# A change to a kernel

A Trainium2 kernel in Tile for eight cores. Each change is traced through the code before it is run; then its result is given, and at the end why.

## The inputs

From the reference program:

~~~python
kernel_name = 'mk_cond_resid_d1_seqx_r2_f8b336'
_drawn_inputs = setup_float32
def setup_float32(seed: int=0):
    np.random.seed(seed)
    _w = jnp.asarray
    def _rec_inputs():
        import jax
        import jax.numpy as jnp
        _rk = jax.random.key(0)
        x = -0.000125 + 0.9999 * jax.random.normal(jax.random.fold_in(_rk, 1), (4, 1024, 1024), jnp.float32)
        _lenS = 1024 - jax.random.randint(jax.random.fold_in(_rk, 7), (4,), 0, max(1, 1024 // 4) + 1, jnp.int32)
        _lenS2 = 1024 - jax.random.randint(jax.random.fold_in(_rk, 8), (4,), 0, max(1, 1024 // 4) + 1, jnp.int32)
        cond_2048 = 7.82532e-05 + 0.0100527 * jax.random.normal(jax.random.fold_in(_rk, 11), (4, 1024), jnp.float32)
        return (x, cond_2048)
    x, cond_2048 = _rec_inputs()
    def _L0_cond_setup():
        import jax, jax.numpy as jnp
        import numpy as np
        NUM_BLOCKS = 8
        NUM_LAYERS = 4
        EPS = 1e-06
        key = jax.random.key(0)
        ks = jax.random.split(key, 6)
        B, S, H = (4, 2048, 1024)
        inputs = jax.random.normal(ks[0], (B, S, H), dtype=jnp.float32)
        query_vectors = jax.random.normal(ks[1], (NUM_LAYERS, H), dtype=jnp.float32) * 0.01
        lim = float(np.sqrt(6.0 / (H + H)))
        Wk = jax.random.uniform(ks[2], (H, H), minval=-lim, maxval=lim, dtype=jnp.float32)
        Wo = jax.random.uniform(ks[3], (H, H), minval=-lim, maxval=lim, dtype=jnp.float32)
        rms_weight = jnp.ones((H,), dtype=jnp.float32)
        ln_gamma = jnp.ones((H,), dtype=jnp.float32)
        ln_beta = jnp.zeros((H,), dtype=jnp.float32)
        return {'inputs': inputs, 'layer_idx': 1, 'rms_weight': rms_weight, 'query_vectors': query_vectors, 'Wk': Wk, 'Wo': Wo, 'ln_gamma': ln_gamma, 'ln_beta': ln_beta}
    _L0_cond_all = _L0_cond_setup()
    _L0_cond_in = {k: v for k, v in _L0_cond_all.items() if k in ('rms_weight', 'Wk', 'Wo', 'ln_gamma', 'ln_beta')}
    del _L0_cond_all
    return {'x': x, 'cond_2048': cond_2048, 'L0_cond_rms_weight': _L0_cond_in['rms_weight'], 'L0_cond_Wk': _L0_cond_in['Wk'], 'L0_cond_Wo': _L0_cond_in['Wo'], 'L0_cond_ln_gamma': _L0_cond_in['ln_gamma'], 'L0_cond_ln_beta': _L0_cond_in['ln_beta']}
def setup_float32(seed=0):
    import zlib
    import numpy as np
    out = dict(_drawn_inputs(seed))
    spreads = {'L0_cond_rms_weight': (1.0, 0.6),
     'L0_cond_ln_gamma': (1.0, 0.2),
     'L0_cond_ln_beta': (0.0, 0.1)}
    factors = {}
    for name, (base, spread) in spreads.items():
        noise = np.random.default_rng([zlib.crc32(name.encode()), seed]).standard_normal(out[name].shape)
        drawn = base * np.exp(spread * noise) if base else spread * noise
        out[name] = jnp.asarray(drawn.astype(out[name].dtype))
    for name, factor in factors.items():
        out[name] = (out[name] * factor).astype(out[name].dtype)
    return out
def setup_inputs():
    return {k: jnp.asarray(v).astype(jnp.bfloat16) for k, v in setup_float32(0).items()}
~~~

## The kernel

This version passes the check below.

~~~python
from concourse import mybir, bass
from concourse.libnrt import ArmIdentity
from concourse.masks import make_identity
from concourse.kernels.custom_comms.operand import get_peer_info
AX8 = ("core_a", "core_b", "hbm")
BF = mybir.dt.bfloat16
F32 = mybir.dt.float32
ACT = mybir.ActivationFunctionType
ALU = mybir.AluOpType
AXL = mybir.AxisListType
POOL = mybir.EngineType.Pool
SP = mybir.EngineType.SP
H = 1024
R8 = 8
CH = 8
def input_shard_spec():
    return {
        "x": (None, AX8, None),
        "cond_2048": (None, AX8),
        "L0_cond_rms_weight": (AX8,),
        "L0_cond_Wk": (AX8, None),
        "L0_cond_Wo": (AX8, None),
    }
def kernel(tc, ins, outs):
    nc = tc.nc
    x, out = ins["x"], outs[0]
    phys = {ArmIdentity(k, n=128).logical: ArmIdentity(k, n=128).pa for k in range(128)}
    groups = [[0], [1], [2, 3]]
    HALF = [slice(0, 512), slice(512, 1024)]
    def send_mask(info):
        mask = info.peer_dma_mask
        return mask
    def after(inst, dep):
        tc.add_manual_dep(
            inst.ins, dep.ins.name,
            mybir.DependencyInfo(mybir.DependencyClass.Sync, mybir.DependencyReason.DATA),
            reason="keep the DMA engines free for the exchange",
        )
    with (
        tc.sbuf_pool(name="sb", bufs=1) as sb,
        tc.tile_pool(name="ps", bufs=1, space=bass.MemoryType.PSUM) as ps,
        tc.tile_pool(name="ps_s", bufs=2, space=bass.MemoryType.PSUM) as ps_s,
        tc.manual_schedule(),
    ):
        xs = [sb.tile([128, H], BF, name=f"x{b}") for b in range(4)]
        wk = [sb.tile([128, 512], BF, name=f"wk{h}") for h in range(2)]
        wo = [sb.tile([128, 512], BF, name=f"wo{h}") for h in range(2)]
        rq = sb.tile([128, 2], BF, name="rq")
        gam = sb.tile([128, H], BF, name="gam")
        grow = sb.tile([1, H], BF, name="grow")
        bet = sb.tile([128, H], BF, name="bet")
        nc.sync.dma_start(out=xs[0][:], in_=x[0])
        for h in range(2):
            nc.sync.dma_start(out=wk[h][:], in_=ins["L0_cond_Wk"][:, HALF[h]])
        nc.sync.dma_start(out=rq[:, 0:1], in_=ins["L0_cond_rms_weight"][:].unsqueeze(1))
        nc.sync.dma_start(out=rq[:, 1:2], in_=ins["cond_2048"][1].unsqueeze(1))
        for h in range(2):
            nc.sync.dma_start(out=wo[h][:], in_=ins["L0_cond_Wo"][:, HALF[h]])
        nc.sync.dma_start(out=grow[:], in_=ins["L0_cond_ln_gamma"][:].unsqueeze(0))
        nc.scalar.preload_act_table_set("natural_log_exp_and_others")
        zero = sb.tile([128, 512], BF, name="zero")
        nc.vector.memset(zero[:], 0.0)
        ones_c = sb.tile([128, 1], BF, name="ones_c")
        nc.vector.memset(ones_c[:], 1.0)
        inv_h = sb.tile([128, 24], BF, name="inv_h")
        nc.vector.memset(inv_h[:], 1.0 / H)
        ones_r = sb.tile([32, 128], BF, name="ones_r")
        nc.vector.memset(ones_r[:], 1.0)
        eps = sb.tile([128, 1], F32, name="eps")
        nc.vector.memset(eps[:], 1e-6)
        ident = sb.tile([128, 128], BF, name="ident")
        make_identity(nc, ident[:])
        ident32 = sb.tile([32, 32], F32, name="ident32")
        make_identity(nc, ident32[:])
        def per_group(name, shape, dt):
            return [sb.tile(shape(len(g)), dt, name=f"{name}{i}") for i, g in enumerate(groups)]
        bl = per_group("bl", lambda nb: [128, nb * CH], BF)
        ball = per_group("ball", lambda nb: [128, R8, nb * CH], BF)
        stl = per_group("stl", lambda nb: [128, 16 * nb], BF)
        stall = per_group("stall", lambda nb: [128, R8, 16 * nb], BF)
        pwl = per_group("pwl", lambda nb: [8 * nb, 128], BF)
        pwall = per_group("pwall", lambda nb: [8 * nb, R8, 128], BF)
        res0 = [sb.tile([128, 512], BF, name=f"res0_{h}") for h in range(2)]
        res = [None] + [sb.tile([128, H], BF, name=f"res{b}") for b in range(1, 4)]
        early = (1, 2, 4, 5, 6)
        rcv = [[None] + [sb.tile([128, H], BF, name=f"rcv{b}_{r}") for r in range(1, 8)] for b in range(4)]
        rch = {r: [sb.tile([128, 512], BF, name=f"rch{r}_{h}") for h in range(2)] for r in early}
        xb = [sb.tile([128, H], BF, name=f"xb{b}") for b in range(4)]
        wkT = [sb.tile([128, 4, 128], BF, name=f"wkT{h}") for h in range(2)]
        woT = [sb.tile([128, 4, 128], BF, name=f"woT{h}") for h in range(2)]
        rwq = sb.tile([128, 1], F32, name="rwq")
        warm = ps.tile([128, 512], F32, name="warm", tag="A0")
        for _ in range(5):
            nc.tensor.matmul(warm[:], zero[:, 0:128], zero[:], start=True, stop=True)
        nc.tensor.matmul(warm[:, 0:128], zero[:, 0:128], zero[:, 0:128], start=True, stop=True)
        shared = [t[:] for t in ball + stall + pwall]
        shared += [t[:] for bb in rcv for t in bb[1:]] + [t[:] for rr in rch.values() for t in rr]
        with tc.collective(replica_groups=[list(range(8))], shared_outs=shared, sems=9 + 1 + 2 + 7 * 4 + 5) as cc:
            sem_b, sem_s, sem_p = cc.sems[0:3], cc.sems[3:6], cc.sems[6:9]
            told = cc.sems[9]
            sent = {8: cc.sems[10], 16: cc.sems[11]}
            it = iter(cc.sems[12:])
            sem_t = [[None] + [next(it) for _ in range(7)] for b in range(4)]
            sem_h = {r: next(it) for r in early}
            def bcast(dst, src, sem):
                cc.remote_dma_broadcast_einops(
                    dst[:], src[:], remote_sem=sem, local_sem=told, repeat="R p f -> S p R f")
                if src is not pwl[-1]:
                    told_inc(src)
                cc.wait_inc(sem, 16, acquire=[dst[:]])
            def told_inc(src, block=False):
                cc.wait_inc(
                    told, nc.gpsimd.remote_dma_broadcast_local_sem_inc, acquire_for_writing=[src[:]],
                    block_collective=block)
            def sums_mm(i, pb, which):
                for k in which:
                    for c in range(CH):
                        nc.tensor.matmul(
                            pb[:, k * CH + c: k * CH + c + 1],
                            xs[groups[i][k]][:, c * 128:(c + 1) * 128], ones_c[:], start=True, stop=True)
            def busy(into, count, width):
                for _ in range(count):
                    nc.tensor.matmul(into[:, 512 - width:512], zero[:, 0:128], zero[:, 0:width], start=True, stop=True)
            def transpose(w, h):
                pt = ps.tile([128, 4, 128], BF, name="pt", tag=f"C{h}")
                for c in range(4):
                    nc.tensor.transpose(pt[:, c, :], w[h][:, c * 128:(c + 1) * 128], ident[:])
                return pt
            def bview(i):
                return ball[i][:].rearrange("p r (b c) -> p c (r b)", c=CH)
            def keys_mm(i):
                pk = ps_s.tile([128, 8 * len(groups[i])], F32, name="pk", tag="sm")
                for c in range(CH):
                    nc.tensor.matmul(pk[:], wkT[c // 4][:, c % 4, :], bview(i)[:, c], start=(c == 0), stop=(c == CH - 1))
                return pk
            def key_stats(i, pk):
                n = 8 * len(groups[i])
                if i == 0:
                    kc = sb.tile([128, n], F32, name="kc")
                    op = nc.vector.tensor_copy(out=kc[:], in_=pk[:])
                    nc.vector.tensor_tensor(out=stl[i][:, 0:n], in0=kc[:], in1=kc[:], op=ALU.mult)
                    nc.vector.tensor_scalar(out=stl[i][:, n:2 * n], in0=kc[:], scalar1=rwq[:, 0:1], scalar2=None, op0=ALU.mult)
                else:
                    nc.scalar.activation(out=stl[i][:, 0:n], in_=pk[:], func=ACT.Square)
                    op = nc.scalar.activation(out=stl[i][:, n:2 * n], in_=pk[:], func=ACT.Copy, scale=rwq[:, 0:1])
                bcast(stall[i], stl[i], sem_s[i])
                return op
            def stats_mm(i, idle=0):
                n = 8 * len(groups[i])
                pst = ps_s.tile([128, 512], F32, name="pst", tag="sm")
                busy(pst, idle, 256)
                for r in range(R8):
                    nc.tensor.matmul(pst[0:n, 0:2 * n], inv_h[:, 0:n], stall[i][:, r], start=(r == 0), stop=(r == R8 - 1))
                return pst[0:n, 0:2 * n]
            def pw_mm(i):
                pp = ps_s.tile([8 * len(groups[i]), 128], F32, name="pp", tag="sm")
                for c in range(CH):
                    nc.tensor.matmul(pp[:], bview(i)[:, c], woT[c // 4][:, c % 4, :], start=(c == 0), stop=(c == CH - 1))
                return pp
            def pw_send(i, pp):
                op = nc.scalar.copy(out=pwl[i][:], in_=pp[:])
                bcast(pwall[i], pwl[i], sem_p[i])
                return op
            class Softmax:
                def __init__(self, i):
                    self.i, self.nb = i, len(groups[i])
                    self.n = n = 8 * self.nb
                    nb = self.nb
                    self.lnv = sb.tile([n, n], F32, name=f"lnv{i}")
                    self.rst = sb.tile([n, n], F32, name=f"rst{i}")
                    self.s = sb.tile([n, 8, nb], F32, name=f"s{i}")
                    self.nm = sb.tile([n, nb], F32, name=f"nm{i}")
                    self.e = sb.tile([n, 8, nb], F32, name=f"e{i}")
                    self.ej = sb.tile([n, 8, nb], F32, name=f"ej{i}")
                    self.es = sb.tile([n, nb], F32, name=f"es{i}")
                    self.ed = sb.tile([n, nb], F32, name=f"ed{i}")
                def rstd(self, pst):
                    self.pst = pst
                    nc.scalar.activation(out=self.lnv[:], in_=pst[:, 0:self.n], func=ACT.Ln, bias=eps[0:self.n, 0:1])
                    nc.scalar.activation(out=self.rst[:], in_=self.lnv[:], func=ACT.Exp, scale=-0.5)
                def score(self):
                    nc.vector.tensor_tensor(
                        out=self.s[:].rearrange("n j b -> n (j b)"), in0=self.pst[:, self.n:2 * self.n], in1=self.rst[:],
                        op=ALU.mult)
                def top(self):
                    nc.vector.tensor_reduce(
                        out=self.nm[:], in_=self.s[:].rearrange("n j b -> n b j"), axis=AXL.X, op=ALU.max, negate=True)
                def exp(self, k=0):
                    nc.scalar.activation(
                        out=self.e[:, :, k], in_=self.s[:, :, k], func=ACT.Exp, bias=self.nm[:, k:k + 1],
                        accum_out=self.es[:, k:k + 1])
                def own(self, k=0):
                    idv = ident32[0:self.n, 0:self.n].rearrange("n (j b) -> n j b", b=self.nb)
                    nc.vector.reciprocal(self.es[:, k:k + 1], self.es[:, k:k + 1])
                    nc.vector.scalar_tensor_tensor(
                        out=self.ej[:, :, k], in0=self.e[:, :, k], scalar=1.0, in1=idv[:, :, k],
                        op0=ALU.mult, op1=ALU.mult, accum_out=self.ed[:, k:k + 1])
                def weights(self, k=0):
                    lh = sb.tile([self.n, 128], BF, name=f"lh{self.i}_{k}")
                    nc.vector.tensor_scalar(
                        out=lh[:], in0=ones_r[0:self.n], scalar1=self.ed[:, k:k + 1], scalar2=self.es[:, k:k + 1],
                        op0=ALU.mult, op1=ALU.mult)
                    return lh
            def y_x(b):
                y = [ps.tile([128, 512], F32, name=f"y{h}", tag=f"{'AC'[b % 2]}{h}") for h in range(2)]
                for h in range(2):
                    nc.tensor.matmul(y[h][:], ident[:], xs[b][:, HALF[h]], start=True, stop=False)
                return y
            def bcast_row(row):
                pg = [ps.tile([128, 512], F32, name=f"pg{h}", tag=f"C{h}") for h in range(2)]
                for h in range(2):
                    nc.tensor.matmul(pg[h][:], ones_r[0:1], row[:, HALF[h]], start=True, stop=True)
                return pg
            def xb_add(b):
                nc.vector.tensor_tensor(out=xb[b][:], in0=xs[b][:], in1=bet[:], op=ALU.add)
            def p_mm(i, y, lh):
                pwf = pwall[i][:].rearrange("n r f -> n (r f)")
                for h in range(2):
                    nc.tensor.matmul(y[h][:], lh[:], pwf[:, HALF[h]], start=False, stop=True)
            class Rows:
                def __init__(self, b, y):
                    self.b, self.y = b, y
                    self.mv = sb.tile([128, 2], F32, name=f"mv{b}")
                    self.rs = sb.tile([128, 1], F32, name=f"rs{b}")
                    self.nmr = sb.tile([128, 1], F32, name=f"nmr{b}")
                    self.z = [sb.tile([128, 512], BF, name=f"z{b}_{h}") for h in range(2)]
                    self.dst = [res0[h][:] if b == 0 else res[b][:, HALF[h]] for h in range(2)]
                def stats(self):
                    bn = sb.tile([128, 2, 6], F32, name=f"bn{self.b}")
                    for h in range(2):
                        nc.vector.bn_stats(out=bn[:, h], in_=self.y[h][:])
                    nc.vector.bn_aggr(out=self.mv[:], in_=bn[:].rearrange("p a b -> p (a b)"))
                def rstd(self):
                    lv = sb.tile([128, 1], F32, name=f"lv{self.b}")
                    nc.scalar.activation(out=lv[:], in_=self.mv[:, 1:2], func=ACT.Ln, bias=eps[:, 0:1])
                    nc.scalar.activation(out=self.rs[:], in_=lv[:], func=ACT.Exp, scale=-0.5)
                def centre(self):
                    nc.vector.scalar_tensor_tensor(
                        out=self.z[0][:], in0=self.y[0][:], scalar=self.mv[:, 0:1], in1=gam[:, HALF[0]],
                        op0=ALU.subtract, op1=ALU.mult)
                def shift(self):
                    nc.vector.tensor_scalar(
                        out=self.nmr[:], in0=self.mv[:, 0:1], scalar1=self.rs[:, 0:1], scalar2=-1.0,
                        op0=ALU.mult, op1=ALU.mult)
                def first(self):
                    nc.vector.scalar_tensor_tensor(
                        out=self.dst[0], in0=self.z[0][:], scalar=self.rs[:, 0:1], in1=xb[self.b][:, HALF[0]],
                        op0=ALU.mult, op1=ALU.add)
                def norm(self):
                    nc.scalar.activation(
                        out=self.z[1][:], in_=self.y[1][:], func=ACT.Identity, scale=self.rs[:, 0:1], bias=self.nmr[:, 0:1])
                def gain(self):
                    nc.vector.tensor_tensor(out=self.z[1][:], in0=self.z[1][:], in1=gam[:, HALF[1]], op=ALU.mult)
                def second(self):
                    nc.vector.tensor_tensor(out=self.dst[1], in0=self.z[1][:], in1=xb[self.b][:, HALF[1]], op=ALU.add)
            def send(b, h=0):
                for arm in tc.SwitchCoreId([POOL], n=128):
                    r = arm.logical % 8
                    base = arm.logical - r
                    if r == 0:
                        for s in range(1, 8):
                            inc = send_mask(get_peer_info(phys[base + s], arm.pa)).bit_count()
                            if b == 0 and s in early:
                                cc.wait_inc(sem_h[s] if h else sem_t[0][s], inc, acquire=[rch[s][h][:]])
                            elif b == 0:
                                cc.wait_inc(sem_t[0][s], inc, acquire=[rcv[0][s][:, HALF[h]]])
                            else:
                                cc.wait_inc(sem_t[b][s], inc, acquire=[rcv[b][s][:]])
                        continue
                    info = get_peer_info(arm.pa, phys[base])
                    if b == 0 and r in early:
                        dst, src, sem = rch[r][h][:], res0[h][:], sem_h[r] if h else sem_t[0][r]
                    elif b == 0:
                        dst, src, sem = rcv[0][r][:, HALF[h]], res0[h][:], sem_t[0][r]
                    else:
                        dst, src, sem = rcv[b][r][:], res[b][:], sem_t[b][r]
                    mask = send_mask(info)
                    cc.remote_dma(
                        dst, src, remote_sem=sem, local_sem=sent[mask.bit_count()], pid=info.peer_pid,
                        routing_id=info.peer_routing_id, dma_engine_mask=mask)
                    cc.wait_inc(
                        sent[mask.bit_count()], mask.bit_count(), acquire_for_writing=[src], block_collective=b == 3)
            pb0 = ps_s.tile([128, CH], F32, name="pb", tag="sm")
            sums_mm(0, pb0, [0])
            busy(warm, 1, 128)
            bl0 = nc.vector.tensor_copy(out=bl[0][:], in_=pb0[:])
            bcast(ball[0], bl[0], sem_b[0])
            after(nc.sync.dma_start(out=xs[1][:], in_=x[1]), bl0)
            pt = transpose(wk, 0)
            nc.vector.tensor_copy(out=wkT[0][:], in_=pt[:])
            pt = ps.tile([128, 2, 128], BF, name="pt", tag="C1")
            for c in range(2):
                nc.tensor.transpose(pt[:, c, :], wk[1][:, c * 128:(c + 1) * 128], ident[:])
            nc.scalar.copy(out=wkT[1][:, 0:2], in_=pt[:])
            pt = ps.tile([128, 2, 128], BF, name="pt", tag="B0")
            for c in range(2):
                nc.tensor.transpose(pt[:, c, :], wk[1][:, (c + 2) * 128:(c + 3) * 128], ident[:])
            nc.vector.tensor_copy(out=wkT[1][:, 2:4], in_=pt[:])
            busy(warm, 2, 128)
            nc.vector.scalar_tensor_tensor(
                out=rwq[:], in0=rq[:, 0:1], scalar=float(H), in1=rq[:, 1:2], op0=ALU.mult, op1=ALU.mult)
            pk = keys_mm(0)
            pt0 = transpose(wo, 0)
            pt1 = transpose(wo, 1)
            kq = key_stats(0, pk)
            after(nc.sync.dma_start(out=bet[:], in_=ins["L0_cond_ln_beta"][:].partition_broadcast(128)), kq)
            nc.scalar.copy(out=woT[0][:], in_=pt0[:])
            nc.vector.tensor_copy(out=woT[1][:], in_=pt1[:])
            sm = [Softmax(i) for i in range(3)]
            y = y_x(0)
            pp = pw_mm(0)
            pst = stats_mm(0)
            pwc = pw_send(0, pp)
            for b in (2, 3):
                after(nc.sync.dma_start(out=xs[b][:], in_=x[b]), pwc)
            pb = ps_s.tile([128, CH], F32, name="pb", tag="sm")
            sums_mm(1, pb, [0])
            nc.vector.tensor_copy(out=bl[1][:], in_=pb[:])
            bcast(ball[1], bl[1], sem_b[1])
            pg = bcast_row(grow)
            idle = ps.tile([128, 512], F32, name="idle", tag="B1")
            busy(idle, 1, 384)
            sm[0].rstd(pst)
            sm[0].score()
            sm[0].top()
            sm[0].exp()
            nc.scalar.copy(out=gam[:, HALF[0]], in_=pg[0][:])
            sm[0].own()
            lh = sm[0].weights()
            pk = keys_mm(1)
            busy(idle, 1, 384)
            key_stats(1, pk)
            nc.scalar.copy(out=gam[:, HALF[1]], in_=pg[1][:])
            p_mm(0, y, lh)
            xb_add(0)
            rows = Rows(0, y)
            rows.stats()
            y = y_x(1)
            pst = stats_mm(1)
            pp = pw_mm(1)
            sm[1].rstd(pst)
            rows.rstd()
            pb = ps_s.tile([128, 2 * CH], F32, name="pb", tag="sm")
            sums_mm(2, pb, [0, 1])
            busy(idle, 2, 512)
            pw_send(1, pp)
            nc.scalar.copy(out=bl[2][:], in_=pb[:])
            bcast(ball[2], bl[2], sem_b[2])
            rows.centre()
            sm[1].score()
            rows.shift()
            rows.norm()
            rows.first()
            send(0, 0)
            sm[1].top()
            sm[1].exp()
            rows.gain()
            sm[1].own()
            rows.second()
            lh = sm[1].weights()
            pk = keys_mm(2)
            pp = pw_mm(2)
            p_mm(1, y, lh)
            key_stats(2, pk)
            pw_send(2, pp)
            send(0, 1)
            xb_add(1)
            pst = stats_mm(2)
            y_next = y_x(2)
            sm[2].rstd(pst)
            for b in range(1, 4):
                rows = Rows(b, y)
                rows.stats()
                rows.rstd()
                if b == 1:
                    sm[2].score()
                rows.centre()
                if b == 1:
                    sm[2].top()
                rows.shift()
                rows.norm()
                rows.first()
                if b == 1:
                    sm[2].exp(0)
                    sm[2].exp(1)
                rows.gain()
                if b < 3:
                    y = y_next
                    sm[2].own(b - 1)
                rows.second()
                if b == 3:
                    told_inc(pwl[-1], block=True)
                send(b)
                if b < 3:
                    p_mm(2, y, sm[2].weights(b - 1))
                    xb_add(b + 1)
                    if b == 1:
                        y_next = y_x(3)
        def store(b, r, src, cols=slice(0, H)):
            nc.sync.dma_start(out=out[b, r * 128:(r + 1) * 128, cols], in_=src[:])
        def halves(r):
            return res0 if r == 0 else rch[r]
        order = (1, 2, 4, 5, 6, 3, 7)
        stores = [(0, r, halves(r)[0], HALF[0]) for r in (0, 1, 2, 4)]
        stores += [(0, r, halves(r)[h], HALF[h]) for r, h in ((0, 1), (5, 0), (6, 0))]
        stores += [(0, r, halves(r)[1], HALF[1]) for r in (1, 2, 4, 5, 6)]
        stores += [(0, r, rcv[0][r]) for r in (3, 7)]
        stores += [(b, r, rcv[b][r] if r else res[b]) for b in range(1, 4) for r in (0,) + order]
        for part in (stores[:-4], stores[-4:]):
            for arm in tc.SwitchCoreId([SP], n=128):
                if arm.logical % 8 == 0:
                    for each in part:
                        store(*each)
            if part[-1] is not stores[-1]:
                nc.sync.keepalive_nop([nc.sync.lower_ap(t[:]) for t in ball + stall + pwall + [src for b, r, src, *_ in part if r]])
~~~

## The check

Each version is built for the chip and then run in the instruction-level simulator with its race detector on. The run must end, and the outputs must be finite and agree with the reference within bounds. A version can fail by a data race, a semaphore race, a deadlock, NaN or inf, wrong values, a read of memory that it has not written, or a refusal by the build. The simulator fills memory that was never written with NaN and refuses most reads of bytes that still belong to an earlier tile. Tile gives a tile its slot at its first write; tiles of one tag take their slots in the order in which the code first writes them, while other ready work may be reordered; a deadlock over slots is found when the kernel is built.

## Change 1, to the kernel above

~~~diff
--- before.py
+++ after.py
@@ -16,8 +16,6 @@
 def input_shard_spec():
     return {
         "x": (None, AX8, None),
-        "cond_2048": (None, AX8),
-        "L0_cond_rms_weight": (AX8,),
         "L0_cond_Wk": (AX8, None),
         "L0_cond_Wo": (AX8, None),
     }
@@ -45,17 +43,18 @@
         xs = [sb.tile([128, H], BF, name=f"x{b}") for b in range(4)]
         wk = [sb.tile([128, 512], BF, name=f"wk{h}") for h in range(2)]
         wo = [sb.tile([128, 512], BF, name=f"wo{h}") for h in range(2)]
-        rq = sb.tile([128, 2], BF, name="rq")
+        rq = sb.tile([8, 2, 128], BF, name="rq")
         gam = sb.tile([128, H], BF, name="gam")
         grow = sb.tile([1, H], BF, name="grow")
-        bet = sb.tile([128, H], BF, name="bet")
+        brow = sb.tile([1, H], BF, name="brow")
         nc.sync.dma_start(out=xs[0][:], in_=x[0])
         for h in range(2):
             nc.sync.dma_start(out=wk[h][:], in_=ins["L0_cond_Wk"][:, HALF[h]])
-        nc.sync.dma_start(out=rq[:, 0:1], in_=ins["L0_cond_rms_weight"][:].unsqueeze(1))
-        nc.sync.dma_start(out=rq[:, 1:2], in_=ins["cond_2048"][1].unsqueeze(1))
+        nc.sync.dma_start(out=rq[:, 0], in_=ins["L0_cond_rms_weight"][:].rearrange("(r p) -> r p", p=128))
+        nc.sync.dma_start(out=rq[:, 1], in_=ins["cond_2048"][1].rearrange("(r p) -> r p", p=128))
         for h in range(2):
             nc.sync.dma_start(out=wo[h][:], in_=ins["L0_cond_Wo"][:, HALF[h]])
+        nc.sync.dma_start(out=brow[:], in_=ins["L0_cond_ln_beta"][:].unsqueeze(0))
         nc.sync.dma_start(out=grow[:], in_=ins["L0_cond_ln_gamma"][:].unsqueeze(0))
         nc.scalar.preload_act_table_set("natural_log_exp_and_others")
         zero = sb.tile([128, 512], BF, name="zero")
@@ -83,18 +82,28 @@
         res0 = [sb.tile([128, 512], BF, name=f"res0_{h}") for h in range(2)]
         res = [None] + [sb.tile([128, H], BF, name=f"res{b}") for b in range(1, 4)]
         early = (1, 2, 4, 5, 6)
+        pairs = {(5, 0), (1, 1), (5, 1)}
         rcv = [[None] + [sb.tile([128, H], BF, name=f"rcv{b}_{r}") for r in range(1, 8)] for b in range(4)]
-        rch = {r: [sb.tile([128, 512], BF, name=f"rch{r}_{h}") for h in range(2)] for r in early}
+        rch = {}
+        for h in range(2):
+            for r in early:
+                if (r, h) in pairs:
+                    rcp = sb.tile([128, 2, 512], BF, name=f"rcp{r}_{h}")
+                    rch[r, h], rch[r + 1, h] = rcp[:, 0], rcp[:, 1]
+                    rch[r, h, "pair"] = rcp[:]
+                elif (r, h) not in rch:
+                    rch[r, h] = sb.tile([128, 512], BF, name=f"rch{r}_{h}")[:]
         xb = [sb.tile([128, H], BF, name=f"xb{b}") for b in range(4)]
         wkT = [sb.tile([128, 4, 128], BF, name=f"wkT{h}") for h in range(2)]
         woT = [sb.tile([128, 4, 128], BF, name=f"woT{h}") for h in range(2)]
-        rwq = sb.tile([128, 1], F32, name="rwq")
+        rwq = sb.tile([8, 128], F32, name="rwq")
+        rwqT = sb.tile([128, 8, 16], BF, name="rwqT")
         warm = ps.tile([128, 512], F32, name="warm", tag="A0")
         for _ in range(5):
             nc.tensor.matmul(warm[:], zero[:, 0:128], zero[:], start=True, stop=True)
         nc.tensor.matmul(warm[:, 0:128], zero[:, 0:128], zero[:, 0:128], start=True, stop=True)
         shared = [t[:] for t in ball + stall + pwall]
-        shared += [t[:] for bb in rcv for t in bb[1:]] + [t[:] for rr in rch.values() for t in rr]
+        shared += [t[:] for bb in rcv for t in bb[1:]] + [t for k, t in rch.items() if len(k) == 3 or (k not in pairs and (k[0] - 1, k[1]) not in pairs)]
         with tc.collective(replica_groups=[list(range(8))], shared_outs=shared, sems=9 + 1 + 2 + 7 * 4 + 5) as cc:
             sem_b, sem_s, sem_p = cc.sems[0:3], cc.sems[3:6], cc.sems[6:9]
             told = cc.sems[9]
@@ -136,22 +145,24 @@
             def key_stats(i, pk):
                 n = 8 * len(groups[i])
                 if i == 0:
-                    kc = sb.tile([128, n], F32, name="kc")
-                    op = nc.vector.tensor_copy(out=kc[:], in_=pk[:])
-                    nc.vector.tensor_tensor(out=stl[i][:, 0:n], in0=kc[:], in1=kc[:], op=ALU.mult)
-                    nc.vector.tensor_scalar(out=stl[i][:, n:2 * n], in0=kc[:], scalar1=rwq[:, 0:1], scalar2=None, op0=ALU.mult)
+                    op = nc.vector.tensor_copy(out=stl[i][:, n:2 * n], in_=pk[:])
+                    nc.vector.tensor_tensor(
+                        out=stl[i][:, 0:n], in0=stl[i][:, n:2 * n], in1=stl[i][:, n:2 * n], op=ALU.mult)
                 else:
                     nc.scalar.activation(out=stl[i][:, 0:n], in_=pk[:], func=ACT.Square)
-                    op = nc.scalar.activation(out=stl[i][:, n:2 * n], in_=pk[:], func=ACT.Copy, scale=rwq[:, 0:1])
+                    op = nc.scalar.copy(out=stl[i][:, n:2 * n], in_=pk[:])
                 bcast(stall[i], stl[i], sem_s[i])
                 return op
-            def stats_mm(i, idle=0):
+            def stats_mm(i):
                 n = 8 * len(groups[i])
-                pst = ps_s.tile([128, 512], F32, name="pst", tag="sm")
-                busy(pst, idle, 256)
+                psq = ps_s.tile([128, 512], F32, name="psq", tag="sm")
+                pdot = ps.tile([128, 512], F32, name="pdot", tag="B0")
                 for r in range(R8):
-                    nc.tensor.matmul(pst[0:n, 0:2 * n], inv_h[:, 0:n], stall[i][:, r], start=(r == 0), stop=(r == R8 - 1))
-                return pst[0:n, 0:2 * n]
+                    nc.tensor.matmul(psq[0:n, 0:n], inv_h[:, 0:n], stall[i][:, r, 0:n], start=(r == 0), stop=(r == R8 - 1))
+                for r in range(R8):
+                    nc.tensor.matmul(
+                        pdot[0:n, 0:n], rwqT[:, r, 0:n], stall[i][:, r, n:2 * n], start=(r == 0), stop=(r == R8 - 1))
+                return psq[0:n, 0:n], pdot[0:n, 0:n]
             def pw_mm(i):
                 pp = ps_s.tile([8 * len(groups[i]), 128], F32, name="pp", tag="sm")
                 for c in range(CH):
@@ -176,11 +187,11 @@
                     self.ed = sb.tile([n, nb], F32, name=f"ed{i}")
                 def rstd(self, pst):
                     self.pst = pst
-                    nc.scalar.activation(out=self.lnv[:], in_=pst[:, 0:self.n], func=ACT.Ln, bias=eps[0:self.n, 0:1])
+                    nc.scalar.activation(out=self.lnv[:], in_=pst[0], func=ACT.Ln, bias=eps[0:self.n, 0:1])
                     nc.scalar.activation(out=self.rst[:], in_=self.lnv[:], func=ACT.Exp, scale=-0.5)
                 def score(self):
                     nc.vector.tensor_tensor(
-                        out=self.s[:].rearrange("n j b -> n (j b)"), in0=self.pst[:, self.n:2 * self.n], in1=self.rst[:],
+                        out=self.s[:].rearrange("n j b -> n (j b)"), in0=self.pst[1], in1=self.rst[:],
                         op=ALU.mult)
                 def top(self):
                     nc.vector.tensor_reduce(
@@ -211,8 +222,18 @@
                 for h in range(2):
                     nc.tensor.matmul(pg[h][:], ones_r[0:1], row[:, HALF[h]], start=True, stop=True)
                 return pg
-            def xb_add(b):
-                nc.vector.tensor_tensor(out=xb[b][:], in0=xs[b][:], in1=bet[:], op=ALU.add)
+            def xb_mm(b, tags):
+                pxb = [ps.tile([128, 512], F32, name=f"pxb{h}", tag=tags[h]) for h in range(2)]
+                for h in range(2):
+                    nc.tensor.matmul(pxb[h][:], ident[:], xs[b][:, HALF[h]], start=True, stop=False)
+                    nc.tensor.matmul(pxb[h][:], ones_r[0:1], brow[:, HALF[h]], start=False, stop=True)
+                return pxb
+            def xb_copy(b, pxb):
+                for h in range(2):
+                    if b == 0:
+                        nc.vector.tensor_copy(out=xb[b][:, HALF[h]], in_=pxb[h][:])
+                    else:
+                        nc.scalar.copy(out=xb[b][:, HALF[h]], in_=pxb[h][:])
             def p_mm(i, y, lh):
                 pwf = pwall[i][:].rearrange("n r f -> n (r f)")
                 for h in range(2):
@@ -246,13 +267,13 @@
                     nc.vector.scalar_tensor_tensor(
                         out=self.dst[0], in0=self.z[0][:], scalar=self.rs[:, 0:1], in1=xb[self.b][:, HALF[0]],
                         op0=ALU.mult, op1=ALU.add)
-                def norm(self):
+                def norm(self, h=1):
                     nc.scalar.activation(
-                        out=self.z[1][:], in_=self.y[1][:], func=ACT.Identity, scale=self.rs[:, 0:1], bias=self.nmr[:, 0:1])
-                def gain(self):
-                    nc.vector.tensor_tensor(out=self.z[1][:], in0=self.z[1][:], in1=gam[:, HALF[1]], op=ALU.mult)
-                def second(self):
-                    nc.vector.tensor_tensor(out=self.dst[1], in0=self.z[1][:], in1=xb[self.b][:, HALF[1]], op=ALU.add)
+                        out=self.z[h][:], in_=self.y[h][:], func=ACT.Identity, scale=self.rs[:, 0:1], bias=self.nmr[:, 0:1])
+                def gain(self, h=1):
+                    nc.vector.tensor_tensor(out=self.z[h][:], in0=self.z[h][:], in1=gam[:, HALF[h]], op=ALU.mult)
+                def second(self, h=1):
+                    nc.vector.tensor_tensor(out=self.dst[h], in0=self.z[h][:], in1=xb[self.b][:, HALF[h]], op=ALU.add)
             def send(b, h=0):
                 for arm in tc.SwitchCoreId([POOL], n=128):
                     r = arm.logical % 8
@@ -261,7 +282,7 @@
                         for s in range(1, 8):
                             inc = send_mask(get_peer_info(phys[base + s], arm.pa)).bit_count()
                             if b == 0 and s in early:
-                                cc.wait_inc(sem_h[s] if h else sem_t[0][s], inc, acquire=[rch[s][h][:]])
+                                cc.wait_inc(sem_h[s] if h else sem_t[0][s], inc, acquire=[rch[s, h]])
                             elif b == 0:
                                 cc.wait_inc(sem_t[0][s], inc, acquire=[rcv[0][s][:, HALF[h]]])
                             else:
@@ -269,7 +290,7 @@
                         continue
                     info = get_peer_info(arm.pa, phys[base])
                     if b == 0 and r in early:
-                        dst, src, sem = rch[r][h][:], res0[h][:], sem_h[r] if h else sem_t[0][r]
+                        dst, src, sem = rch[r, h], res0[h][:], sem_h[r] if h else sem_t[0][r]
                     elif b == 0:
                         dst, src, sem = rcv[0][r][:, HALF[h]], res0[h][:], sem_t[0][r]
                     else:
@@ -297,19 +318,22 @@
                 nc.tensor.transpose(pt[:, c, :], wk[1][:, (c + 2) * 128:(c + 3) * 128], ident[:])
             nc.vector.tensor_copy(out=wkT[1][:, 2:4], in_=pt[:])
             busy(warm, 2, 128)
-            nc.vector.scalar_tensor_tensor(
-                out=rwq[:], in0=rq[:, 0:1], scalar=float(H), in1=rq[:, 1:2], op0=ALU.mult, op1=ALU.mult)
             pk = keys_mm(0)
             pt0 = transpose(wo, 0)
             pt1 = transpose(wo, 1)
-            kq = key_stats(0, pk)
-            after(nc.sync.dma_start(out=bet[:], in_=ins["L0_cond_ln_beta"][:].partition_broadcast(128)), kq)
+            key_stats(0, pk)
+            nc.vector.tensor_tensor(out=rwq[:], in0=rq[:, 0], in1=rq[:, 1], op=ALU.mult)
+            prw = ps.tile([128, 8], F32, name="prw", tag="B0")
+            nc.tensor.matmul(prw[:], rwq[:], ident32[0:8, 0:8], start=True, stop=True)
             nc.scalar.copy(out=woT[0][:], in_=pt0[:])
             nc.vector.tensor_copy(out=woT[1][:], in_=pt1[:])
+            nc.vector.tensor_copy(out=rwqT[:], in_=prw[:].unsqueeze(2).to_broadcast([128, 8, 16]))
             sm = [Softmax(i) for i in range(3)]
             y = y_x(0)
             pp = pw_mm(0)
             pst = stats_mm(0)
+            pxb = xb_mm(0, ("B1", "C0"))
+            xb_copy(0, pxb)
             pwc = pw_send(0, pp)
             for b in (2, 3):
                 after(nc.sync.dma_start(out=xs[b][:], in_=x[b]), pwc)
@@ -332,7 +356,6 @@
             key_stats(1, pk)
             nc.scalar.copy(out=gam[:, HALF[1]], in_=pg[1][:])
             p_mm(0, y, lh)
-            xb_add(0)
             rows = Rows(0, y)
             rows.stats()
             y = y_x(1)
@@ -344,14 +367,14 @@
             sums_mm(2, pb, [0, 1])
             busy(idle, 2, 512)
             pw_send(1, pp)
-            nc.scalar.copy(out=bl[2][:], in_=pb[:])
-            bcast(ball[2], bl[2], sem_b[2])
             rows.centre()
             sm[1].score()
             rows.shift()
             rows.norm()
             rows.first()
+            nc.scalar.copy(out=bl[2][:], in_=pb[:])
             send(0, 0)
+            bcast(ball[2], bl[2], sem_b[2])
             sm[1].top()
             sm[1].exp()
             rows.gain()
@@ -364,52 +387,59 @@
             key_stats(2, pk)
             pw_send(2, pp)
             send(0, 1)
-            xb_add(1)
             pst = stats_mm(2)
+            pxb = xb_mm(1, ("B1", "B0"))
             y_next = y_x(2)
             sm[2].rstd(pst)
+            xb_copy(1, pxb)
             for b in range(1, 4):
                 rows = Rows(b, y)
                 rows.stats()
                 rows.rstd()
+                rows.shift()
+                for h in range(2):
+                    rows.norm(h)
                 if b == 1:
                     sm[2].score()
-                rows.centre()
-                if b == 1:
                     sm[2].top()
-                rows.shift()
-                rows.norm()
-                rows.first()
-                if b == 1:
                     sm[2].exp(0)
                     sm[2].exp(1)
-                rows.gain()
+                if b < 3:
+                    pxb = xb_mm(b + 1, ("B1", "B0"))
+                    xb_copy(b + 1, pxb)
+                rows.gain(0)
+                rows.second(0)
                 if b < 3:
                     y = y_next
                     sm[2].own(b - 1)
-                rows.second()
+                rows.gain(1)
+                rows.second(1)
                 if b == 3:
                     told_inc(pwl[-1], block=True)
                 send(b)
                 if b < 3:
                     p_mm(2, y, sm[2].weights(b - 1))
-                    xb_add(b + 1)
                     if b == 1:
                         y_next = y_x(3)
-        def store(b, r, src, cols=slice(0, H)):
-            nc.sync.dma_start(out=out[b, r * 128:(r + 1) * 128, cols], in_=src[:])
-        def halves(r):
-            return res0 if r == 0 else rch[r]
+        def store(dst, src):
+            nc.sync.dma_start(out=dst, in_=src)
+        def rows_of(b, r, cols=slice(0, H), n=1):
+            dst = out[b, r * 128:(r + n) * 128, cols]
+            return dst if n == 1 else dst.rearrange("(n p) c -> p n c", n=n)
         order = (1, 2, 4, 5, 6, 3, 7)
-        stores = [(0, r, halves(r)[0], HALF[0]) for r in (0, 1, 2, 4)]
-        stores += [(0, r, halves(r)[h], HALF[h]) for r, h in ((0, 1), (5, 0), (6, 0))]
-        stores += [(0, r, halves(r)[1], HALF[1]) for r in (1, 2, 4, 5, 6)]
-        stores += [(0, r, rcv[0][r]) for r in (3, 7)]
-        stores += [(b, r, rcv[b][r] if r else res[b]) for b in range(1, 4) for r in (0,) + order]
+        stores = [(rows_of(0, 0, HALF[0]), res0[0][:])]
+        stores += [(rows_of(0, r, HALF[0]), rch[r, 0]) for r in (1, 2, 4)]
+        stores += [(rows_of(0, 0, HALF[1]), res0[1][:])]
+        stores += [(rows_of(0, 5, HALF[0], 2), rch[5, 0, "pair"])]
+        stores += [(rows_of(0, 1, HALF[1], 2), rch[1, 1, "pair"])]
+        stores += [(rows_of(0, 4, HALF[1]), rch[4, 1])]
+        stores += [(rows_of(0, 5, HALF[1], 2), rch[5, 1, "pair"])]
+        stores += [(rows_of(0, r), rcv[0][r][:]) for r in (3, 7)]
+        stores += [(rows_of(b, r), (rcv[b][r] if r else res[b])[:]) for b in range(1, 4) for r in (0,) + order]
         for part in (stores[:-4], stores[-4:]):
             for arm in tc.SwitchCoreId([SP], n=128):
                 if arm.logical % 8 == 0:
                     for each in part:
                         store(*each)
             if part[-1] is not stores[-1]:
-                nc.sync.keepalive_nop([nc.sync.lower_ap(t[:]) for t in ball + stall + pwall + [src for b, r, src, *_ in part if r]])
+                nc.sync.keepalive_nop([nc.sync.lower_ap(t) for t in [t[:] for t in ball + stall + pwall] + [src for _, src in part]])
~~~

### Trace

**Step 1. The hunks in order.**
- Spec: `cond_2048` and `L0_cond_rms_weight` become whole on each core.
- Loads: `rq` is `[8, 2, 128]`. `brow` `[1, H]` replaces `bet`.
- `rch` is a dict of APs. Three `rcp` tiles `[128, 2, 512]` hold pairs. `rwq` is `[8, 128]`, and `rwqT` `[128, 8, 16]` is new. The `shared` list is rebuilt.
- `key_stats` sends raw keys. `stats_mm` uses `psq` (tag `sm`) and `pdot` (tag `B0`).
- `Softmax.rstd` and `score` read a tuple.
- `xb_add` becomes `xb_mm` (PE, two tags) plus `xb_copy` (DVE for b=0, otherwise ACT).
- `norm`, `gain` and `second` take `h`. `send` uses the new keys.
- `prw` (tag `B0`) and the `rwqT` copy are added. `xb_mm(0)` uses B1 and C0.
- The copy to `bl[2]` and its broadcast move around `send(0, 0)`.
- `xb_mm(1, ("B1", "B0"))` and `xb_copy(1)` come before the loop. The loop body is reordered.
- Stores use pairs. The keepalive list is wider.

**Step 2. Are the weights the right ones?** `rq[:, 0]` is `[8, 128]` from `"(r p) -> r p"`, so row r holds weights r*128 to r*128+127. Core r holds rows r*128 onward of Wk, so `stall[:, r]` has key r*128+p on partition p. `prw = rwq.T @ ident32[0:8, 0:8]` is `[128, 8]`, and column r is copied 16 times. For group 2, n=16, and `rwqT[:, r, 0:16]` fits. The old factor was H times 1/H, so the new dot carries the same scale. Squares of bf16 keys lose little. Values agree.

**Step 3. Are the operands legal?** `score` has one PSUM input (`pst[1]`) and one SBUF input. `prw` is an fp32 matmul with K=8, M=128, N=8. `ones_r[0:1]` and `brow` both start at partition 0, K=1. `brow` is written by its sync DMA. All PSUM writes from PE are single-bank: `[128, 512]` fp32 is 2 KiB. No fault here.

**Step 4. `rch` and `shared`.** For h=0, tiles 1, 2 and 4 are single, 5 makes the pair, and 6 is found present and skipped. For h=1, 1 makes a pair with 2, 4 is single, and 5 pairs with 6. `shared` takes the three pair APs and (1,0), (2,0), (4,0), (4,1); (2,1), (6,0) and (6,1) drop out through `(k[0] - 1, k[1]) not in pairs`. Every received byte is listed once. Bytes per partition stay at ten times 1 KiB. `brow` replaces `bet` at 2 KiB; the other growth is about 1 KiB.

**Step 5. Stores.** `dst.rearrange("(n p) c -> p n c", n=2)` is on the DRAM side, and the SBUF side keeps partitions in dim 0. Row (5+n)*128+p matches `rcp[:, n]`. The first part ends with b=3 r=4; the last four are 5, 6, 3 and 7. The added keepalive reads are of `res0` and `res`, which every core writes.

**Step 6. Does moving `bcast(ball[2], ...)` behind `send(0, 0)` make cores wait on each other?** Rank 0 waits in that send for each peer's first half. A peer's half needs group 0 only, through `rows.first()`, not `ball[2]`. `told` is still waited on after each broadcast except `pwl[-1]`, which the loop waits for at b=3. No cycle arises there.

**Step 7. Slots of `sm`.** The sequence is pb0, pk0, pp0, psq0, pb1, pk1, psq1, pp1, pb2, pk2, pp2, psq2. pb2 needs psq1 or pp1 gone: `sm[1].rstd` reads psq1 on ACT earlier in ACT's order. `bl[2]` is copied after `rows.norm()`, and pk2 can take the other slot. psq2 follows the reads of pk2 in `key_stats(2, pk)`. All of these are released.

**Step 8. B1, C0 and early B0.** B1: pxb0, `idle`, pxb1, pxb2, pxb3. pxb0 is freed by the DVE copy; `idle` ends at `busy(idle, 2, 512)`. C0: pt, pt0, pxb0, `pg[0]`, y1, y3. B0: pt, prw, pdot0, pdot1, pdot2, then `pxb[1]` for b=1. prw is freed by the `rwqT` copy, pdot0 by `sm[0].score()`, pdot1 by `sm[1].score()`. Each reader depends only on earlier work.

**Step 9. When is pdot2 freed for `xb_mm(1, ("B1", "B0"))`?** Its only reader is `sm[2].score()`, now inside the loop at b=1. Follow the engines in written order.
- PE: stats 2 into psq2 and pdot2, pxb1[0] into B1, then pxb1[1] into B0, which waits for the score on DVE.
- ACT: `sm[2].rstd` (Ln, Exp), `xb_copy` h=0, then `xb_copy` h=1, which waits for pxb1[1] on PE. Behind it stands `rows.rstd()` for b=1.
- DVE: `rows.stats()`, then `rows.shift()`, which reads `self.rs[:, 0:1]`, written by `rows.rstd()` on ACT. Behind it stands `sm[2].score()`.

So score waits behind shift, shift on ACT's `rstd`, `rstd` behind `xb_copy` h=1, that copy on the PE write, and the PE write on score. The loop closes. ps has `bufs=1`, so no second B0 slot exists.

**Step 10. Could reordering break the cycle?** Data alone has no cycle: score needs only pdot2 and `rst`, and `rows.rstd` needs only `mv`. If ACT took `rows.rstd` ahead of the blocked copy, or DVE took score ahead of shift, it would run. The kernel sets `tc.manual_schedule()`, which points to the written order on each engine; the implementation of that mode is not printed. The Trainium skill's PSUM page calls the ScalarE and VectorE queues strict FIFO, so once emitted in that order nothing passes.

**Step 11. The rest of the loop.** For b=1, `xb_mm(2)` needs B1 and B0 after `xb_copy(1)`, and its ACT copy follows in order. `y_x(3)` needs C0 and C1 after `norm(0)` and `norm(1)` of b=1. `xb[b]` is written before `second(0)`. These close.

**Step 12. Weighing.** Values, slots of `sm`, semaphores and stores hold. The B0 slot is asked for by `xb_mm(1, ...)` while the read that frees it is written behind work needing `xb_copy(1)` to end. Under written order per engine this is a certain deadlock, met when the kernel is built; only free reordering would escape. The forecast is a deadlock over tag B0.

Verdict before the run: it deadlocks (chance of passing: 30 in 100).

### Result

The version deadlocked.

~~~text
concourse.bass_interp.DeadlockException: Deadlock detected!
Tile pxb1_1208 (needed by I-1211, InstMatmult from kernel.py::228) is waiting for a slot of tag 'B0' of pool 'ps' (bufs=1); all of that tag's slots are held by pdot_1190.
If the tiles on a line above must be live at the same time, raise bufs= for their tag or give some of them another tag.
Core 0, ins I-1212, InstMatmult from kernel.py::229 deadlocked waiting for instruction I-1211, InstMatmult from kernel.py::228 to start in instruction I-1212
Core 0, ins I-1215, InstMatmult from kernel.py::218 deadlocked waiting for instruction I-1212, InstMatmult from kernel.py::229 to start in instruction I-1215
Core 0, ins I-1216, InstMatmult from kernel.py::218 deadlocked waiting for instruction I-1215, InstMatmult from kernel.py::218 to start in instruction I-1216
Core 0, ins I-1220, InstTensorCopy from kernel.py::236 deadlocked waiting for instruction I-1212, InstMatmult from kernel.py::229 to complete in instruction I-1220
Core 0, ins I-1231, InstActivation from kernel.py::256 deadlocked waiting for instruction I-1220, InstTensorCopy from kernel.py::236 to start in instruction I-1231
Core 0, ins I-1232, InstActivation from kernel.py::257 deadlocked waiting for instruction I-1231, InstActivation from kernel.py::256 to complete in instruction I-1232
Core 0, ins I-1233, InstTensorScalarPtr from kernel.py::263 deadlocked waiting for instruction I-1232, InstActivation from kernel.py::257 to complete in instruction I-1233
Core 0, ins I-1234, InstActivation from kernel.py::271 deadlocked waiting for instruction I-1233, InstTensorScalarPtr from kernel.py::263 to complete in instruction I-1234
Core 0, ins I-1234, InstActivation from kernel.py::271 deadlocked waiting for instruction I-1232, InstActivation from kernel.py::257 to complete in instruction I-1234
Core 0, ins I-1235, InstActivation from kernel.py::271 deadlocked wait
~~~

## Trying a fix

Step 9 found this fault: I-1211 is its write of pxb1_1208, pdot_1190 its pdot2, I-1220 the blocked ACT copy and I-1233 the shift ahead of the score. A repair must let `xb_mm(1, ...)` and `xb_copy(1, pxb)` finish before `stats_mm(2)` takes B0; `sm[1].score()` already frees it there.

~~~diff
--- before.py
+++ after.py
@@ -388,9 +388,9 @@
             pw_send(2, pp)
             send(0, 1)
+            pxb = xb_mm(1, ("B1", "B0"))
+            xb_copy(1, pxb)
             pst = stats_mm(2)
-            pxb = xb_mm(1, ("B1", "B0"))
             y_next = y_x(2)
             sm[2].rstd(pst)
-            xb_copy(1, pxb)
             for b in range(1, 4):
                 rows = Rows(b, y)
~~~

B0 now passes from pdot1 to `pxb[1]` of b=1, then to pdot2, then to `pxb[1]` of b=2. The first copy precedes `sm[2].rstd` on ACT, and `sm[2].score()` is written before `xb_mm(2)`. No tile or byte is added. The remaining risk is a race or wrong value in the pair transfers or stores that the deadlock hid; the trace found none, so a pass is likely. Chance of passing: 82 in 100.

The patched version passed the check.

The pass confirms that taking `xb_mm(1, ...)` and `xb_copy(1, pxb)` ahead of `stats_mm(2)` cures the fault and that no fault stood behind it; the patched version was not run on a chip. "A repair must let" is too strong: writing `sm[2].score()` ahead of `rows.shift()` would also open the chain, though that was not run. The patch puts pdot2 behind both copies and keeps the rest of the change.

## Why change 1 failed

The rule comes from the code and the message: with `tc.manual_schedule()` each engine keeps its written order, and a single-slot tag is freed only by its tile's last use. The printed message shows that order for PE and ACT; it is cut off before the score, so the score's place behind the shift on DVE is read from the code. Before the change no such wait existed: `xb_add` used SBUF tiles alone, `stats_mm(2)` wrote to tag `sm`, and `sm[2].score()` stood ahead of `rows.shift()`.

On a chip. The build stops while the instructions are being ordered, so no program exists and nothing reaches a chip.

The trace in hindsight. The forecast was right, by the right cause, and step 9 decided it.

Step 6 is false where it says "Rank 0 waits in that send for each peer's first half": here `cc.wait_inc` without `block_collective=True` executes nothing; later accesses to the acquired buffers wait. Likewise "`told` is still waited on after each broadcast": those are declarations, and of the waits on `told` only `told_inc(pwl[-1], block=True)` executes as a Pool wait. "A peer's half needs group 0 only" holds for the data alone: in written order `sm[1].rstd(pst)` stands ahead of `rows.rstd()` on ACT and `sm[1].score()` ahead of `rows.first()` on DVE, so the half also waits for group 1's exchange. It still does not need `ball[2]`, so the step's conclusion stands.

Step 9 says that score is "now inside the loop", but it was there before the change as well; what is new is that `rows.shift()` stands ahead of it.

Step 10 rested on a guess about `tc.manual_schedule()`; the message's wait for an earlier ACT instruction "to start" settles that ACT keeps the written order. The slot lists of steps 7 and 8 recount correctly, and the patched version passed with all of them except the one exchange of order in B0.

To carry over. When a manually scheduled kernel gives a new tile to a tag whose slots are all held, find the last use of the tile whose slot it takes and check, in written order per engine, that this use does not stand behind work that needs the new tile, directly or through waits on other engines.
